# Attention phase: two heads of every block get their probabilities transposed on the TensorEngine instead of by DMA, with new item orders, PSUM placement and semaphore counts

A Trainium2 kernel in raw Bass, reviewed for correctness before it was run.

## The reference

~~~python
import numpy as np
import jax
import jax.numpy as jnp
def _softmax(x, axis=-1):
    return jax.nn.softmax(x, axis=axis)
def _gelu(x):
    return jax.nn.gelu(x, approximate=True)
def _silu(x):
    return jax.nn.silu(x)
def _sigmoid(x):
    return jax.nn.sigmoid(x)
def _layernorm(x, axis=-1, eps=1e-05):
    m = jnp.mean(x, axis=axis, keepdims=True)
    v = jnp.var(x, axis=axis, keepdims=True)
    return (x - m) / jnp.sqrt(v + eps)
def _scatter_add(tgt, idx, src, axis=0):
    return tgt.at[idx].add(src)
def _segment_sum(src, seg, n):
    return jax.ops.segment_sum(src, seg, n)
kernel_name = 'mk_macaron_d1_jaxref_r4_7d5bcb'
def setup_inputs(seed: int=0):
    np.random.seed(seed)
    _w = jnp.asarray
    def _L0_attn_setup():
        import jax, jax.numpy as jnp
        import numpy as np
        LOCAL_RADIUS = 127
        TOKENS_PER_BLOCK = 16
        NEG = -1000000000.0
        def _concat_3_blocks(x):
            p = jnp.pad(x, [(0, 0), (1, 1), (0, 0), (0, 0), (0, 0)])
            return jnp.concatenate([p[:, :-2], p[:, 1:-1], p[:, 2:]], axis=2)
        def _softmax_with_extra_logit(x, axis=-1):
            m = jnp.maximum(jax.lax.stop_gradient(x.max(axis, keepdims=True)), 0)
            unnorm = jnp.exp(x - m)
            denom = unnorm.sum(axis, keepdims=True) + jnp.exp(-m)
            return unnorm / denom
        key = jax.random.key(seed)
        ks = jax.random.split(key, 5)
        B, L, D, H, dh = (2, 1024, 256, 16, 64)
        return {'x': jax.random.normal(ks[0], (B, L, D), jnp.float32), 'Wq': jax.random.normal(ks[1], (D, H, dh), jnp.float32) * 0.02, 'Wk': jax.random.normal(ks[2], (D, H, dh), jnp.float32) * 0.02, 'Wv': jax.random.normal(ks[3], (D, H, dh), jnp.float32) * 0.02, 'Wo': jax.random.normal(ks[4], (H, dh, D), jnp.float32) * 0.02}
    _L0_attn_in = _L0_attn_setup()
    def _L0_ffn_setup():
        import jax, jax.numpy as jnp
        import numpy as np
        EPS = 1e-08
        def _ternary_linear(x, w):
            alpha = jnp.mean(jnp.abs(w))
            w_t = jnp.sign(w) * (jnp.abs(w) > 0.5 * alpha).astype(w.dtype)
            w_q = w + jax.lax.stop_gradient(w_t - w)
            d = x.shape[-1]
            rms = jnp.sqrt(jnp.sum(x * x, axis=-1, keepdims=True)) / jnp.sqrt(jnp.asarray(d, x.dtype))
            x_norm = x / (rms + EPS)
            return jnp.einsum('bsd,fd->bsf', x_norm, w_q)
        key = jax.random.key(seed)
        k1, k2, k3 = jax.random.split(key, 3)
        d_model, d_ff = (256, 1024)
        B, S = (4, 1024)
        x = jax.random.normal(k1, (B, S, d_model), dtype=jnp.float32)
        w_up = jax.random.normal(k2, (d_ff, d_model), dtype=jnp.float32) * 0.02
        w_down = jax.random.normal(k3, (d_model, d_ff), dtype=jnp.float32) * 0.02
        return {'x': x, 'w_up': w_up, 'w_down': w_down}
    _L0_ffn_in = _L0_ffn_setup()
    _d = {'L0_attn_x': _L0_attn_in['x'], 'L0_attn_Wq': _L0_attn_in['Wq'], 'L0_attn_Wk': _L0_attn_in['Wk'], 'L0_attn_Wv': _L0_attn_in['Wv'], 'L0_attn_Wo': _L0_attn_in['Wo'], 'L0_ffn_w_up': _L0_ffn_in['w_up'], 'L0_ffn_w_down': _L0_ffn_in['w_down']}
    _x0 = _d['L0_attn_x']
    _d['L0_attn_x'] = jax.random.normal(jax.random.fold_in(jax.random.key(seed), 1), (4, 2048, 256), dtype=_x0.dtype)
    del _x0
    return _d
def reference(L0_attn_x, L0_attn_Wq, L0_attn_Wk, L0_attn_Wv, L0_attn_Wo, L0_ffn_w_up, L0_ffn_w_down):
    def _L0_attn_ref(x, Wq, Wk, Wv, Wo):
        import jax, jax.numpy as jnp
        import numpy as np
        LOCAL_RADIUS = 127
        TOKENS_PER_BLOCK = 16
        NEG = -1000000000.0
        def _concat_3_blocks(x):
            p = jnp.pad(x, [(0, 0), (1, 1), (0, 0), (0, 0), (0, 0)])
            return jnp.concatenate([p[:, :-2], p[:, 1:-1], p[:, 2:]], axis=2)
        def _softmax_with_extra_logit(x, axis=-1):
            m = jnp.maximum(jax.lax.stop_gradient(x.max(axis, keepdims=True)), 0)
            unnorm = jnp.exp(x - m)
            denom = unnorm.sum(axis, keepdims=True) + jnp.exp(-m)
            return unnorm / denom
        B, L, D = x.shape
        H, dh = (Wq.shape[1], Wq.shape[2])
        bl = LOCAL_RADIUS + 1
        nb = L // bl
        G = L // TOKENS_PER_BLOCK
        q = jnp.einsum('bld,dhk->blhk', x, Wq) / jnp.sqrt(jnp.asarray(dh, x.dtype))
        k = jnp.einsum('bld,dhk->blhk', x, Wk)
        v = jnp.einsum('bld,dhk->blhk', x, Wv)
        block_ids = jnp.arange(L) // TOKENS_PER_BLOCK
        one_hot = jax.nn.one_hot(block_ids, G, dtype=x.dtype)
        g = jnp.einsum('bld,lg->bgd', x, one_hot)
        side_k = jnp.einsum('bgd,dhk->bghk', g, Wk)
        side_v = jnp.einsum('bgd,dhk->bghk', g, Wv)
        qb = q.reshape(B, nb, bl, H, dh)
        kb = _concat_3_blocks(k.reshape(B, nb, bl, H, dh))
        vb = _concat_3_blocks(v.reshape(B, nb, bl, H, dh))
        k_cat = jnp.concatenate([kb, jnp.broadcast_to(side_k[:, None], (B, nb, G, H, dh))], axis=2)
        v_cat = jnp.concatenate([vb, jnp.broadcast_to(side_v[:, None], (B, nb, G, H, dh))], axis=2)
        logits = jnp.einsum('bnqhd,bnkhd->bnhqk', qb, k_cat)
        q_idx = jnp.arange(bl)[:, None]
        k_idx = jnp.arange(3 * bl)[None, :]
        rel = k_idx - bl - q_idx
        b_idx = jnp.arange(nb)[:, None, None]
        k_pos = (b_idx - 1) * bl + k_idx
        valid = (jnp.abs(rel) <= LOCAL_RADIUS) & (k_pos >= 0) & (k_pos < L)
        local_bias = jnp.where(valid, 0.0, NEG).astype(logits.dtype)
        side_bias = jnp.zeros((nb, bl, G), logits.dtype)
        bias = jnp.concatenate([local_bias, side_bias], axis=-1)
        logits = logits + bias[None, :, None]
        probs = _softmax_with_extra_logit(logits, axis=-1)
        y = jnp.einsum('bnhqk,bnkhd->bnqhd', probs, v_cat)
        y = y.reshape(B, L, H, dh)
        return jnp.einsum('blhk,hkd->bld', y, Wo)
    def _L0_ffn_ref(x, w_up, w_down):
        import jax, jax.numpy as jnp
        import numpy as np
        EPS = 1e-08
        def _ternary_linear(x, w):
            alpha = jnp.mean(jnp.abs(w))
            w_t = jnp.sign(w) * (jnp.abs(w) > 0.5 * alpha).astype(w.dtype)
            w_q = w + jax.lax.stop_gradient(w_t - w)
            d = x.shape[-1]
            rms = jnp.sqrt(jnp.sum(x * x, axis=-1, keepdims=True)) / jnp.sqrt(jnp.asarray(d, x.dtype))
            x_norm = x / (rms + EPS)
            return jnp.einsum('bsd,fd->bsf', x_norm, w_q)
        h = jax.nn.gelu(_ternary_linear(x, w_up), approximate=False)
        return _ternary_linear(h, w_down)
    x = L0_attn_x
    x = x + 0.5 * _L0_ffn_ref(_layernorm(x, axis=-1), L0_ffn_w_up, L0_ffn_w_down)
    x = x + _L0_attn_ref(_layernorm(x, axis=-1), L0_attn_Wq, L0_attn_Wk, L0_attn_Wv, L0_attn_Wo)
    x = x + 0.5 * _L0_ffn_ref(_layernorm(x, axis=-1), L0_ffn_w_up, L0_ffn_w_down)
    return x
_drawn_inputs = setup_inputs
def setup_inputs(seed=0):
    import zlib
    import numpy as np
    out = dict(_drawn_inputs(seed))
    spreads = {}
    factors = {'L0_attn_Wq': 2.959, 'L0_attn_Wk': 3.139}
    for name, (base, spread) in spreads.items():
        noise = np.random.default_rng([zlib.crc32(name.encode()), seed]).standard_normal(out[name].shape)
        drawn = base * np.exp(spread * noise) if base else spread * noise
        out[name] = jnp.asarray(drawn.astype(out[name].dtype))
    for name, factor in factors.items():
        out[name] = (out[name] * factor).astype(out[name].dtype)
    return out
~~~

## The kernel before

This version passed the check below.

Parts that the change does not touch are left out, as marked.

~~~python
import concourse.bass as bass
import numpy as np
from concourse import mybir
from contextlib import ExitStack
F32 = mybir.dt.float32
F16 = mybir.dt.float16
BF16 = mybir.dt.bfloat16
I32 = mybir.dt.int32
U16 = mybir.dt.uint16
ALU = mybir.AluOpType
ACT = mybir.ActivationFunctionType
AX_X = mybir.AxisListType.X
AX_XY = mybir.AxisListType.XY
RMAX = bass.bass_isa.ReduceOp.max
RADD = bass.bass_isa.ReduceOp.add
P = 128
D = 256
KD = D // P
FF = 1024
NF = FF // P
H, DH = 16, 64
HD = H * DH
NPAIR = H // 2
BATCH, SEQ = 4, 2048
NBLK = BATCH * SEQ // P
BLK_PER_BATCH = SEQ // P
TB = 4
TOK = TB * P
NTILE = NBLK // TB
GROUP = 16
GPB = P // GROUP
LN_EPS = 1e-5
RMS_EPS = 1e-8
NEG = -1.0e30
FRONT, BEHIND = 1, 3
HI, LO = 0, 1
INNER, FIRST, LAST = 0, 1, 2
LEFT, SIDE_TILE, OWN, RIGHT = range(4)
PRELOADED = 2
class Persistent:
    def __init__(self, nc, ctx):
        def sb(name, shape, dt):
            return ctx.enter_context(nc.sbuf_tensor(name, shape, dt))
# ... lines 44 to 60 left out
def prepare(nc, w, x_in, wq, wk, wv, wo, w_up, w_down):
    with ExitStack() as ctx:
        def sb(name, shape, dt):
            return ctx.enter_context(nc.sbuf_tensor(name, shape, dt))
        def sem(name):
            return ctx.enter_context(nc.semaphore(name))
# ... lines 67 to 80 left out
        turned = [ctx.enter_context(nc.psum_tensor(f"turned{i}", [P, 4, P], F16)) for i in range(2)]
# ... lines 82 to 205 left out
def ffn_phase(nc, w, x_in=None, out=None):
    first = x_in is not None
    tag = "a" if first else "c"
    with ExitStack() as ctx:
        def sb(name, shape, dt):
            return ctx.enter_context(nc.sbuf_tensor(f"{name}_{tag}", shape, dt))
        def psum(name, shape, dt=F32):
            return ctx.enter_context(nc.psum_tensor(f"{name}_{tag}", shape, dt))
        def sem(name):
            return ctx.enter_context(nc.semaphore(f"{name}_{tag}"))
# ... lines 216 to 272 left out
        def _(sp):
# ... lines 274 to 287 left out
            if out is not None:
                dst = out.rearrange("b (n p) d -> p (b n) d", p=P)
                with sp.Fori(0, NTILE) as t:
                    sp.wait_ge(y_added, t * TB + TB)
                    separate(sp)
                    sp.dma_start(dst[:, bass.ds(t * TB, TB), :],
                                 w.x[:, bass.ds(t * TB + FRONT, TB), :]).then_inc(stored, 16)
                sp.wait_ge(stored, 16 * NTILE)
        @block.gpsimd
        def _(pool):
            nc.gpsimd.memset(ones[:], 1.0).then_inc(const_ready, 1)
            nc.gpsimd.memset(pow_exp[:, 0], -0.5).then_inc(const_ready, 1)
            nc.gpsimd.memset(pow_exp[:, 1:], 0.5).then_inc(const_ready, 1)
            pool.wait_ge(const_ready, 3)
            def rstd(t):
                pool.wait_ge(var_ready, t + 1)
                nc.gpsimd.tensor_tensor(pow_out[:], pow_in[:], pow_exp[:, 1:], ALU.pow).then_inc(rms_step, 1)
                pool.wait_ge(rms_step, 2 * t + 1)
                separate(pool)
                nc.gpsimd.tensor_scalar(rms_eps[:], pow_out[:, 0], RMS_EPS, None, ALU.mult).then_inc(rms_step, 1)
                pool.wait_ge(rms_step, 2 * t + 2)
                nc.gpsimd.tensor_tensor(rms[:], rms_eps[:], pow_out[:, 1], ALU.add).then_inc(rstd_ready, 1)
            def h_lo(t, b, c):
                pool.wait_ge(hhi_ready, t * 4 + c + 1)
                if not known(t) or t >= 2:
                    pool.wait_ge(down_done, (t - 1) * TB)
                f = slice(2 * c, 2 * c + 2)
                nc.gpsimd.tensor_tensor(hs[LO][b][:, f], h[:, f], hs[HI][b][:, f],
                                        ALU.subtract).then_inc(hlo_ready, 1)
            def step(t, b):
# ... lines 318 to 323 left out
                if earlier:
                    pool.wait_ge(var2_ready, t - 1)
                    nc.gpsimd.tensor_tensor(rstd2[:], var_eps2[:], pow_exp[:, 0], ALU.pow).then_inc(rstd2_ready, 1)
                if not known(t) or t + 1 < NTILE:
# ... lines 328 to 331 left out
                if not known(t) or 1 <= t <= NTILE:
                    pool.wait_ge(ms_ready, t)
                    nc.gpsimd.tensor_tensor(h_rms[:], ms[:], pow_exp[:, 1], ALU.pow).then_inc(h_rms_step, 1)
                    pool.wait_ge(h_rms_step, t)
                    separate(pool)
                    nc.gpsimd.tensor_scalar(h_rms_eps[:], h_rms[:], 2 * RMS_EPS, None, ALU.add).then_inc(h_rms_ready, 1)
                if earlier:
                    pool.wait_ge(xn2hi_ready, t - 1)
                    pool.wait_ge(g_done, t - 1)
                    nc.gpsimd.tensor_tensor(xn2s[LO][:], xn2[:], xn2s[HI][:], ALU.subtract).then_inc(xn2lo_ready, 1)
                if busy:
# ... lines 343 to 346 left out
        def _(dve):
# ... lines 348 to 352 left out
            def normalise_begin(t, b):
# ... lines 354 to 363 left out
                nc.vector.tensor_scalar(pow_in[:, 0], mv[:, :, 1], LN_EPS, None, ALU.add)
                nc.vector.tensor_scalar(pow_in[:, 1], mv[:, :, 1], 0.0, None, ALU.max).then_inc(var_ready, 1)
            def blk(t, c):
                return w.block(t * TB + c)
            def normalise_end(t):
                dve.wait_ge(rstd_ready, t + 1)
                step_of(nc.vector.reciprocal(in_scale[:], rms[:]))
                if not known(t) or t >= 1:
                    dve.wait_ge(turned, t * 2)
                for c in range(TB):
                    nc.vector.tensor_scalar(xn[:, c], blk(t, c), mv[:, c, 0:1], in_scale[:, c:c + 1],
# ... lines 375 to 389 left out
            def mean_square(t):
                dve.wait_ge(s_done, t + 1)
                nc.vector.tensor_scalar(ms[:], s_ps[:, :, 0], 4.0 / FF, None, ALU.mult).then_inc(ms_ready, 1)
            def output_scale(t):
                dve.wait_ge(h_rms_ready, t + 1)
# ... lines 395 to 400 left out
            def second_begin(t):
# ... lines 402 to 409 left out
                step_of(last)
                nc.vector.tensor_scalar(var_eps2[:], mv2[:, :, 1], LN_EPS, None, ALU.add).then_inc(var2_ready, 1)
            def second_end(t):
                dve.wait_ge(rstd2_ready, t + 1)
# ... lines 414 to 472 left out
        def _(pe):
            def turn(t):
                for k in range(KD):
                    if not known(t) or t >= 1:
                        pe.wait_ge(xlo_ready, t * 2)
                    for c in range(TB):
                        pe.wait_ge(xn_ready, t * TB + c + 1)
                        last = nc.tensor.transpose(xT_ps[:, k, c * P:(c + 1) * P], xn[:, c, k * P:(k + 1) * P],
                                                   w.ident32[:])
                    last.then_inc(turned, 1)
            def up(t, b, pair):
                if pair == 0:
# ... lines 485 to 502 left out
            def down(t, b, c):
# ... lines 504 to 513 left out
                last.then_inc(down_done, 1)
            def side(t):
                pe.wait_ge(xn2lo_ready, t + 2)
                pe.wait_ge(g_copied, t + 1)
# ... lines 518 to 542 left out
        @block.scalar
        def _(act):
            def x_hi(t, b):
                for k in range(KD):
                    act.wait_ge(turned, t * 2 + k + 1)
                    if not known(t) or t >= 2:
                        act.wait_ge(up_done, (t - 1) * NF)
                    nc.scalar.activation(xt[HI][b][:, k], xT_ps[:, k], ACT.Copy).then_inc(xhi_ready, 1)
            def hidden(t, b, pair):
                for f in (2 * pair, 2 * pair + 1):
                    act.wait_ge(up_done, t * NF + f + 1)
                    if not known(t) or t >= 1:
                        act.wait_ge(hlo_ready, t * 4 - 4 + pair + 1)
                    nc.scalar.activation(h[:, f], h_ps[f % 2][:], ACT.Gelu).then_inc(gelu_done, 1)
                both = slice(2 * pair, 2 * pair + 2)
                act.wait_ge(gelu_done, t * NF + 2 * pair + 2)
                if not known(t) or t >= 2:
                    act.wait_ge(down_done, (t - 1) * TB)
                nc.scalar.activation(hs[HI][b][:, both], h[:, both], ACT.Copy).then_inc(hhi_ready, 1)
                if not known(t) or t >= 1:
                    act.wait_ge(half_summed if pair < 2 else sqsum_ready, t)
                nc.scalar.activation(hsq[:, :, both].rearrange("p n f -> p f n"), h[:, both], ACT.Square).then_inc(sq_done, 1)
            def step(t, b):
                if known(t) and t == 0:
                    x_hi(0, 0)
                for pair in range(4):
                    if pair == 3 and (not known(t) or t + 1 < NTILE):
                        x_hi(t + 1, 1 - b)
                    if not known(t) or t < NTILE:
                        hidden(t, b, pair)
                    if pair == 1 and first and (not known(t) or t >= 2):
                        act.wait_ge(xn2_ready, (t - 1) * TB)
                        act.wait_ge(g_done, t - 1)
                        nc.scalar.activation(xn2s[HI][:], xn2[:], ACT.Copy).then_inc(xn2hi_ready, 1)
            tiles(act, step)
def attention_phase(nc, w):
    V1, Q0, XTR, Q1, K0, YT1, K1, OUTP, YT0, V0 = PLAIN = range(10)
    SK0, SK1, SV0, SV1 = range(10, 14)
    FIRST_ORDER = [SK1, V1, Q0, XTR, Q1, SV1, K0, YT1, K1, OUTP, YT0, V0]
    LAST_ORDER = [V1, Q0, XTR, Q1, K0, YT1, K1, SK0, OUTP, YT0, V0, SV0]
    PIECES = [[(V1, 0)], [(V1, 1)], [(Q0, 0)], [(Q0, 1)], [(XTR, 0), (Q1, 0)], [(Q1, 1)], [(K0, 0)], [(K0, 1), (YT1, 0)],
              [(K1, 0)], [(K1, 1)], [(OUTP, 0)], [(OUTP, 1)], [(OUTP, 2)], [(OUTP, 3)],
              [(YT0, 0), (V0, 0)], [(V0, 1)]]
    XTR_SLOT = 4
    FIRST_SIDE = {0: SK1, 5: SV1}
    LAST_SIDE = {9: SK0, 15: SV0}
    TURNS = (XTR, YT1, YT0)
    KEYS, QUERIES, VALUES = (K0, K1, SK0, SK1), (Q0, Q1), (V0, V1, SV0, SV1)
    SECOND = (K1, Q1, V1, SK1, SV1, YT1)
    N_PIECES = {k: 1 if k in TURNS else 4 if k == OUTP else 2 for k in range(14)}
    NI = len(PLAIN)
    RING = 4
    SIDE = RING
    U = RING * H
    ROUNDS = BLK_PER_BATCH // RING
    STATS_SLOT, NORM_SLOT = 12, 14
    SCORE_AHEAD, EXP_AHEAD, SPLIT_AHEAD, TURN_AHEAD, PV_LAG = 4, 3, 2, 1, 2
    NBUF = 4
    NPARTS = 8
    CLEARED = 1 + NBUF + NPARTS + 1 + 3
    PRE = [(XTR, 0), (K0, 0), (K1, 0), (XTR, 1), (V0, 0), (V1, 0), (K0, 1), (K1, 1), (V0, 1), (Q0, 0), (Q1, 0),
           (SV0, 0), (SK0, 0)]
    PRE_ORDER = [kind for kind, _ in PRE]
    PRE_ITEMS = len(PRE)
    with ExitStack() as ctx:
        def sb(name, shape, dt):
            return ctx.enter_context(nc.sbuf_tensor(name, shape, dt))
        def psum(name, shape, dt=F32):
            return ctx.enter_context(nc.psum_tensor(name, shape, dt))
        def sem(name):
            return ctx.enter_context(nc.semaphore(name))
# ... lines 614 to 636 left out
        class Events:
            def __init__(self, name, ahead=0):
                self.sem, self.ahead = sem(name), ahead
            def wait(self, eng, n):
                eng.wait_ge(self.sem, n + 1 + self.ahead)
        scores_done = Events("scores_done", 1)
        max_done = Events("max_done")
# ... lines 644 to 656 left out
        passed = sem("b_passed")
        block = ctx.enter_context(nc.Block())
        def separate(eng):
            eng.sem_inc(passed, 1)
        class At:
            def __init__(self, b, i):
                self.first, self.last = (isinstance(i, int) and i == 0), (isinstance(i, int) and i == ROUNDS - 1)
                self.round = b * ROUNDS + i
                self.heads = self.round * U
                self.eights = self.round * (U // NPARTS)
                self.halves = self.round * (2 * RING)
                self.blocks = self.round * RING
                sides = b * 4 + (0 if self.first else 2)
                self.items = self.round * (NI * RING) + (sides + PRE_ITEMS)
                self.his = self.round * ((NI - 1) * RING) + (sides + PRE_ITEMS)
                self.orders = [PLAIN] * RING
                if self.first:
                    self.orders = [FIRST_ORDER] + [PLAIN] * (RING - 1)
                if self.last:
                    self.orders = [PLAIN] * (RING - 1) + [LAST_ORDER]
            def offset(self, j, kind):
                if j < 0:
                    return PLAIN.index(kind) - NI
                return sum(len(o) for o in self.orders[:j]) + self.orders[j].index(kind)
            def item(self, j, kind):
                return self.items + self.offset(j, kind)
            def hi(self, j, kind):
                outputs = j + (kind in self.orders[j][self.orders[j].index(OUTP):]) if j >= 0 else 0
                return self.his + (self.offset(j, kind) - outputs)
            def before(self, j):
                return self.items + sum(len(o) for o in self.orders[:j])
            def place(self, j, kind):
                if kind in TURNS:
                    return y_ps[int(kind != YT0)], None
                prefix = LAST_ORDER if self.first else [*PLAIN]
                order = [*prefix, *(k for o in self.orders for k in o)]
                at = len(prefix) + self.offset(j, kind)
                banked = [n for n in range(at) if order[n] not in TURNS]
                before = sum(n >= len(prefix) for n in banked) if j >= 0 else -1
                return bank_of_item(len([k for k in PRE_ORDER if k not in TURNS]) + before), at - banked[-2]
        class End(At):
            def __init__(self):
                self.first = self.last = False
                self.heads, self.halves, self.blocks = NBLK * H, NBLK * 2, NBLK
                self.eights = NBLK * H // NPARTS
                self.items = PRE_ITEMS + 4 * BATCH + NI * NBLK
                self.his = PRE_ITEMS + 4 * BATCH + (NI - 1) * NBLK
        def bank_of_item(n):
            return item_ps[n % 2]
        def pre_bank(index):
            return y_ps[0] if PRE_ORDER[index] == XTR else \
                bank_of_item(sum(k not in TURNS for k in PRE_ORDER[:index]))
        def side_item(at, j, h):
            if at.first and j == 0:
                return FIRST_SIDE.get(h)
            if at.last and j == RING - 1:
                return LAST_SIDE.get(h)
            return None
        def finished(at, j, h):
            side = side_item(at, j, h)
            return [(j, k) for k, piece in PIECES[h] if piece == N_PIECES[k] - 1] + ([(j, side)] if side else [])
        def due(at, u):
            j, h = divmod(u, H)
            if u == 0:
                return [] if at.first else [(-1, k) for _, k in finished(at, -1, H - 1)]
            return finished(at, j, h - 1) if h else finished(at, j - 1, H - 1)
        def due_late(at, u):
            return finished(at, RING - 1, H - 1) if at.last and u == U - 1 else []
        def batches(eng, body):
            with eng.Fori(0, BATCH) as b:
# ... lines 727 to 730 left out
        def place_of(at, v):
# ... lines 732 to 735 left out
                return LAST
            return INNER
        def columns(place):
            return slice(P if place == FIRST else 0, 3 * P if place == LAST else 4 * P)
        def tiles_of(at, v):
            j, place = v // H, place_of(at, v)
            tiles = [(LEFT, (j - 1) % RING), (SIDE_TILE, SIDE), (OWN, j % RING), (RIGHT, (j + 1) % RING)]
            return [(t, slot) for t, slot in tiles if (t, place) not in ((LEFT, FIRST), (RIGHT, LAST))]
        def turn_count(at, v):
            return (at.eights + v // NPARTS + 2) * 16
        def half(v):
            return (v % H) // (H // 2)
        @block.sync
        def _(sp):
            def turn_probs(at, v):
                plo_done.wait(sp, at.heads + v)
                separate(sp)
                pv_done.wait(sp, at.heads + v - NBUF)
                separate(sp)
                sp.dma_start_transpose(pt[v % NBUF][:], parts_of[v % NPARTS][:].rearrange("p s n -> p (s n)")
                                       ).then_inc(turned[v % NPARTS], 16)
            def body(at, b):
                for u in range(U):
                    turn_probs(at, u + TURN_AHEAD)
            sp.wait_ge(cleared, CLEARED)
            for n in range(NPARTS):
                sp.dma_start_transpose(pt[n % NBUF][:], parts_of[n][:].rearrange("p s n -> p (s n)")).then_inc(turned[n], 16)
                sp.wait_ge(turned[n], 16)
            for v in range(TURN_AHEAD):
                turn_probs(At(0, 0), v)
            batches(sp, body)
            end = End()
            for n in range(NPARTS):
                sp.wait_ge(turned[n], turn_count(end, n if n < TURN_AHEAD else n - NPARTS))
        @block.gpsimd
        def _(pool):
            nc.gpsimd.memset(minus_half[:], -0.5).then_inc(half_set, 1)
            pool.wait_ge(half_set, 1)
            def inverse_deviation(n):
                pool.wait_ge(var_done, n + 1)
                nc.gpsimd.tensor_tensor(rstd[:], var_eps[:], minus_half[:], ALU.pow).then_inc(rstd_done, 1)
            def split_low(at, v):
                cols = columns(place_of(at, v))
                phi_done.wait(pool, at.heads + v)
                nc.gpsimd.tensor_tensor(parts_of[v % NPARTS][:, LO, cols], probs[v % NBUF][:, cols],
                                        parts_of[v % NPARTS][:, HI, cols], ALU.subtract).then_inc(plo_done.sem, 1)
            def body(at, b):
                for u in range(U):
                    j, h = divmod(u, H)
                    split_low(at, u + SPLIT_AHEAD)
                    if h == STATS_SLOT + 1:
                        inverse_deviation(at.blocks + j + 3)
            inverse_deviation(0)
# ... lines 789 to 802 left out
        def _(pe):
            def parts(out, left, right, tiles, n):
# ... lines 805 to 808 left out
                return last
            def bank_free(index, gap):
                pe.wait_ge(lo_done, index - (gap - 1))
            def project(kind, bank, source, pieces=(0, 1)):
                c = int(kind in SECOND)
                if kind not in VALUES:
# ... lines 815 to 821 left out
                    cols = slice(512 * c, 512 * c + 512)
                    last = parts(bank[:], source, lambda k, s: w.wqkv[2][:, s, k, cols], pieces, KD)
                if 1 in pieces:
                    last.then_inc(item_done, 1)
            def turn_x(bank, n):
                pe.wait_ge(xn_done, n + 1)
                for k in range(KD):
                    last = nc.tensor.transpose(bank[:, k * P:(k + 1) * P], xn[:, k * P:(k + 1) * P], w.ident32[:])
                last.then_inc(item_done, 1)
            def turn_y(h, e):
                bank = y_ps[h]
                y_done.wait(pe, e)
                for r in range(4):
                    last = nc.tensor.transpose(bank[:, r * P:(r + 1) * P], y[h][:, r * P:(r + 1) * P], w.ident32[:])
                last.then_inc(item_done, 1)
            def project_out(bank, turned_y, pieces=(0, 1, 2, 3)):
                if 2 in pieces:
                    pe.wait_ge(lo_done, turned_y + 1)
                per = NPAIR // 4
                last = parts(bank[:, 0:D], lambda k, s: yt[:, s, k, :], lambda k, s: w.wo[:, s, k, :],
                             range(per * pieces[0], per * (pieces[-1] + 1)), NPAIR)
                if 3 in pieces:
                    last.then_inc(item_done, 1)
            def block_source(n):
                return lambda k, s: xt[n % 2][:, k, s, :]
            def scores(at, v):
                j, h = divmod(v, H)
                pair, place = h // 2, place_of(at, v)
                if v >= NBUF:
                    exp_done.wait(pe, at.heads + v + 1 - NBUF)
                if h == 0 and v:
                    pe.wait_ge(lo_done, at.item(j - 1, SK0 if place == FIRST else K0) + 1)
                if h == H // 2:
                    pe.wait_ge(lo_done, at.item(j, SK1) + 1 if place == FIRST else at.item(j - 1, K1) + 1)
                cols = slice(pair * P, (pair + 1) * P)
                todo, started = tiles_of(at, v), False
# ... lines 858 to 867 left out
                        odd = nc.tensor.matmul(score_ps[v % NBUF + 1][:, t * P:(t + n) * P],
                                               qs[DH:P, j % 2, q_part, cols], kr[DH:P, slot:slot + n, k_part, cols],
                                               start=not started, stop=ends, skip_group_check=True)
                        started = True
                even.then_inc(scores_done.sem, 1)
                odd.then_inc(scores_done.sem, 1)
            def values(at, v):
                j, h = divmod(v, H)
                if h == 0:
                    pe.wait_ge(lo_done, at.before(j))
                if h == H // 2:
                    pe.wait_ge(lo_done, at.item(j, YT1) + 1)
                pe.wait_ge(turned[v % NPARTS], turn_count(at, v))
                out = y_ps[half(v)][:, (h % 8) * DH:(h % 8 + 1) * DH]
                passes = [(t, slot, a, b) for t, slot in tiles_of(at, v) for a, b in ((HI, HI), (HI, LO), (LO, HI))]
                for n, (t, slot, a, b) in enumerate(passes):
                    last = nc.tensor.matmul(out, pt[v % NBUF][:, 4 * a + t, :],
                                            vr[:, slot, b, h * DH:(h + 1) * DH],
                                            start=(n == 0), stop=(n == len(passes) - 1))
                last.then_inc(pv_done.sem, 1)
            def side_source(b):
                return lambda k, s: w.g[:, k, s, bass.ts(b, P)]
            def block_item(at, b, j, kind, pieces):
                index = at.item(j, kind)
                bank, gap = at.place(j, kind)
                if kind == XTR:
                    y_done.wait(pe, at.halves + 2 * j - 1)
                    turn_x(bank, at.blocks + j + 2)
                    return
                if kind == YT0:
                    turn_y(0, at.halves + 2 * j)
                    return
                if kind == YT1:
                    pe.wait_ge(lo_done, at.item(j, XTR) + 1)
                    turn_y(1, at.halves + 2 * j - 1)
                    return
                if 0 in pieces:
                    bank_free(index, gap)
                if kind == OUTP:
                    project_out(bank, at.item(j, YT1), pieces)
                elif kind in (SK0, SV0):
                    project(kind, bank, side_source(b + 1), pieces)
                elif kind in (SK1, SV1):
                    project(kind, bank, side_source(b), pieces)
                else:
                    if kind == K0 and 0 in pieces:
                        pe.wait_ge(lo_done, at.item(j, XTR) + 1)
                    project(kind, bank, block_source(j if kind in (K0, K1, V0) else j + 1), pieces)
            for index, (kind, n) in enumerate(PRE):
# ... lines 917 to 920 left out
                if len(earlier) > 1:
                    bank_free(index, index - earlier[-2])
                pe.wait_ge(lo_done, PRE.index((XTR, n)) + 1)
                project(kind, pre_bank(index), side_source(0) if kind in (SK0, SV0) else block_source(n))
            def body(at, b):
                for u in range(U):
# ... lines 927 to 932 left out
                    for kind, piece in PIECES[h]:
                        if kind not in TURNS:
                            block_item(at, b, j, kind, (piece,))
                    if h == XTR_SLOT:
                        block_item(at, b, j, XTR, (0,))
                    if side in (SK0, SV0, SV1):
                        block_item(at, b, j, side, (0, 1))
                    values(at, u - PV_LAG)
                    for kind, piece in PIECES[h]:
                        if kind in (YT0, YT1):
                            block_item(at, b, j, kind, (piece,))
            pe.wait_ge(cleared, CLEARED)
            pe.wait_ge(y_cleared, 1)
            pe.wait_ge(lo_done, PRE_ITEMS)
            pe.sem_inc(pv_done.sem, NBUF + 1 - PV_LAG)
            pe.sem_inc(scores_done.sem, 1)
            for v in range(0, SCORE_AHEAD, 2):
                scores(At(0, 0), v)
            batches(pe, body)
            end = End()
            values(end, -2)
            values(end, -1)
            turn_y(1, end.halves - 1)
            pe.wait_ge(lo_done, end.items)
            project_out(item_ps[0], end.items)
        def destination(kind, part, xt_parity, slot):
            c = int(kind in SECOND)
            if kind == XTR:
                return xt[xt_parity][:, :, part, :]
            if kind in KEYS:
                return kr[:, slot, part, 512 * c:512 * c + 512]
            if kind in QUERIES:
                return qs[:, slot, part, 512 * c:512 * c + 512]
            if kind in VALUES:
                return vr[:, slot, part, 512 * c:512 * c + 512]
            return yt[:, part, 4 * c:4 * c + 4, :]
        def result(kind, bank):
            if kind == XTR:
                return bank[:, 0:KD * P].rearrange("p (k n) -> p k n", k=KD)
            return bank[:].rearrange("p (c n) -> p c n", c=4) if kind in (YT0, YT1) else bank[:]
        def ring_slot(j, kind):
            if kind in QUERIES:
                return (j + 1) % 2
            return SIDE if kind in (SK0, SK1, SV0, SV1) else (j + (1 if kind == V1 else 2)) % RING
        @block.scalar
        def _(act):
            def high(kind, index, bank, xt_parity, slot, waits=()):
                act.wait_ge(item_done, index + 1)
                for s, n in waits:
                    act.wait_ge(s, n)
                dst, src = destination(kind, HI, xt_parity, slot), result(kind, bank)
                nc.scalar.activation(dst, src, ACT.Copy).then_inc(hi_done, 1)
            for index, (kind, n) in enumerate(PRE):
                waits = [(cleared, CLEARED)] if kind == SV0 else []
                high(kind, index, pre_bank(index), n % 2, SIDE if kind in (SV0, SK0) else n, waits)
            def item(at, j, kind):
                if kind == OUTP:
                    return
                waits = []
                if kind in (Q0, Q1, K0, K1, SK1):
                    waits = [(scores_done.sem, at.heads + H * j + scores_done.ahead)]
                if kind == SK0:
                    waits = [(scores_done.sem, at.heads + H * j + H // 2 + scores_done.ahead)]
                if kind == V0:
                    waits = [(pv_done.sem, at.heads + H * j + pv_done.ahead)]
                if kind == SV0:
                    waits = [(pv_done.sem, at.heads + (H * j + H // 2) + pv_done.ahead)]
                if kind == SV1:
                    waits = [(pv_done.sem, at.heads + pv_done.ahead)]
                high(kind, at.item(j, kind), at.place(j, kind)[0], j % 2, ring_slot(j, kind), waits)
            def exponentials(at, v):
                j, h = divmod(v, H)
                max_done.wait(act, at.heads + v)
                cols = columns(place_of(at, v))
                separate(act)
                plo_done.wait(act, at.heads + v - NBUF)
                separate(act)
                nc.scalar.activation(probs[v % NBUF][:, cols], score_ps[v % NBUF][:, cols], ACT.Exp, bias=bias[:, j % 2, h:h + 1],
                                     scale=-1.0, accum_out=sums[:, j % 2, h:h + 1]).then_inc(exp_done.sem, 1)
                if h % 8 == 7:
                    eight = slice(h - 7, h + 1)
                    nc.scalar.activation(extra[:, j % 2, eight], bias[:, j % 2, eight],
                                         ACT.Exp).then_inc(extra_done.sem, 1)
            def split_high(at, v):
                cols = columns(place_of(at, v))
                exp_done.wait(act, at.heads + v)
                separate(act)
                act.wait_ge(turned[v % NPARTS], turn_count(at, v - NPARTS))
                separate(act)
                nc.scalar.activation(parts_of[v % NPARTS][:, HI, cols], probs[v % NBUF][:, cols],
                                     ACT.Copy).then_inc(phi_done.sem, 1)
            def body(at, b):
                for u in range(U):
                    split_high(at, u + SPLIT_AHEAD)
# ... lines 1027 to 1040 left out
        def _(dve):
# ... lines 1042 to 1045 left out
            def step_done():
                dve.wait_ge(dve_step, count["base"] + count["n"])
            def low(kind, hi_index, bank, xt_parity, slot):
                dve.wait_ge(hi_done, hi_index + 1)
                dst, hi = (destination(kind, part, xt_parity, slot) for part in (LO, HI))
                src = result(kind, bank)
                nc.vector.tensor_tensor(dst, src, hi, ALU.subtract).then_inc(lo_done, 1)
            def largest(at, v):
                j, h = divmod(v, H)
                cols = columns(place_of(at, v))
                scores_done.wait(dve, at.heads + v)
                separate(dve)
                nc.vector.tensor_tensor_reduce(out=score_ps[v % NBUF][:, cols], in0=score_ps[v % NBUF][:, cols],
                                               in1=w.mask[:, cols], scale=w.neg_qk_scale[:], scalar=0.0, op0=ALU.add,
                                               op1=ALU.min, accum_out=bias[:, j % 2, h:h + 1]).then_inc(max_done.sem, 1)
            def add_out(index, n, bank):
                dve.wait_ge(item_done, index + 1)
                nc.vector.scalar_tensor_tensor(out=w.block(n), in0=bank[:, 0:D], scalar=w.vo_scale[:],
                                               in1=w.block(n), op0=ALU.mult, op1=ALU.add).then_inc(lo_done, 1)
            def moments(n):
                mark(nc.vector.bn_stats(stats[:], w.block(n)))
# ... lines 1067 to 1070 left out
            def add_eps():
                step_done()
                nc.vector.tensor_scalar(var_eps[:], mv[:, 1:2], LN_EPS, None, ALU.add).then_inc(var_done, 1)
            def statistics(n):
                moments(n)
                mean_variance()
                add_eps()
            def normalise_x(n, items_before):
                dve.wait_ge(rstd_done, n + 1)
                if items_before is not None:
                    dve.wait_ge(item_done, items_before)
                nc.vector.tensor_scalar(xn[:], w.block(n), mv[:, 0:1], rstd[:], ALU.subtract,
                                        ALU.mult).then_inc(xn_done, 1)
            def denominators(at, v):
                j, h = divmod(v, H)
                eight = slice(h - 7, h + 1)
                extra_done.wait(dve, at.halves + 2 * j + half(v))
                mark(nc.vector.tensor_tensor(denom[:], sums[:, j % 2, eight], extra[:, j % 2, eight], ALU.add))
            def invert_denominators():
                step_done()
                mark(nc.vector.reciprocal(rden[:], denom[:]))
            def normalise_y(at, v, items_before):
                step_done()
                pv_done.wait(dve, at.heads + v)
                dve.wait_ge(item_done, items_before)
                nc.vector.tensor_tensor(y[half(v)][:].rearrange("p (h e) -> p h e", h=8),
                                        y_ps[half(v)][:].rearrange("p (h e) -> p h e", h=8),
                                        rden[:].unsqueeze(2).broadcast_to([P, 8, DH]),
                                        ALU.mult).then_inc(y_done.sem, 1)
            nc.vector.memset(y_ps[1][:], 0.0).then_inc(y_cleared, 1)
            statistics(0)
            normalise_x(0, None)
            for index, (kind, n) in enumerate(PRE):
                low(kind, index, pre_bank(index), n % 2, SIDE if kind in (SV0, SK0) else n)
                if kind == XTR:
                    statistics(n + 1)
                    normalise_x(n + 1, index + 1)
            def item(at, j, kind):
                if kind == OUTP:
                    add_out(at.item(j, kind), at.blocks + j - 1, at.place(j, kind)[0])
# ... lines 1111 to 1113 left out
            PER_ROUND = RING * (2 + 2 * 2)
# ... lines 1115 to 1149 left out
_INS = ["L0_attn_x", "L0_attn_Wq", "L0_attn_Wk", "L0_attn_Wv", "L0_attn_Wo", "L0_ffn_w_up", "L0_ffn_w_down"]
# ... lines 1151 to 1157 left out
def kernel(**inputs):
# ... lines 1159 to 1162 left out
    for name in _INS:
        a = np.ascontiguousarray(inputs[name])
        arrays[f"in_{name}"] = a
        args.append(nc.dram_tensor(f"in_{name}", a.shape, mybir.dt.from_np(a.dtype), kind="ExternalInput").ap())
    args.append(nc.dram_tensor("out_x", (BATCH, SEQ, D), F32, kind="ExternalOutput").ap())
# ... lines 1168 to 1171 left out
~~~

## The change

The change takes heads 1 and 12 of each block off the split-then-DMA-transpose path. TensorE transposes their fp32 probabilities into a free PSUM bank (`y_ps[0]` for `PT1`, the bank of `V0` for `PT12`). The existing high/low item machinery then writes the two 16-bit halves straight into `pt`. The counts for `phi_done`, `plo_done` and `turned` are rewritten to count only the 14 heads per block that still use DMA.

~~~diff
--- before.py
+++ after.py
@@ -575,22 +575,26 @@
                         act.wait_ge(g_done, t - 1)
                         nc.scalar.activation(xn2s[HI][:], xn2[:], ACT.Copy).then_inc(xn2hi_ready, 1)
             tiles(act, step)
 def attention_phase(nc, w):
-    V1, Q0, XTR, Q1, K0, YT1, K1, OUTP, YT0, V0 = PLAIN = range(10)
-    SK0, SK1, SV0, SV1 = range(10, 14)
-    FIRST_ORDER = [SK1, V1, Q0, XTR, Q1, SV1, K0, YT1, K1, OUTP, YT0, V0]
-    LAST_ORDER = [V1, Q0, XTR, Q1, K0, YT1, K1, SK0, OUTP, YT0, V0, SV0]
-    PIECES = [[(V1, 0)], [(V1, 1)], [(Q0, 0)], [(Q0, 1)], [(XTR, 0), (Q1, 0)], [(Q1, 1)], [(K0, 0)], [(K0, 1), (YT1, 0)],
-              [(K1, 0)], [(K1, 1)], [(OUTP, 0)], [(OUTP, 1)], [(OUTP, 2)], [(OUTP, 3)],
+    PT1, V1, Q0, XTR, Q1, K0, YT1, K1, PT12, OUTP, YT0, V0 = PLAIN = range(12)
+    SK0, SK1, SV0, SV1 = range(12, 16)
+    FIRST_ORDER = [SK1, PT1, V1, Q0, XTR, Q1, SV1, K0, YT1, K1, PT12, OUTP, YT0, V0]
+    LAST_ORDER = [PT1, V1, Q0, XTR, Q1, K0, YT1, K1, SK0, PT12, OUTP, YT0, V0, SV0]
+    PIECES = [[(V1, 0), (PT1, 0)], [(V1, 1)], [(Q0, 0)], [(Q0, 1)], [(XTR, 0), (Q1, 0)], [(Q1, 1)], [(K0, 0)], [(K0, 1), (YT1, 0)],
+              [(K1, 0)], [(K1, 1)], [(OUTP, 0)], [(OUTP, 1), (PT12, 0)],
+              [(OUTP, 2)], [(OUTP, 3)],
               [(YT0, 0), (V0, 0)], [(V0, 1)]]
     XTR_SLOT = 4
     FIRST_SIDE = {0: SK1, 5: SV1}
     LAST_SIDE = {9: SK0, 15: SV0}
-    TURNS = (XTR, YT1, YT0)
+    BY_PE = {1: PT1, 12: PT12}
+    TURNS = (XTR, YT1, YT0, PT1, PT12)
     KEYS, QUERIES, VALUES = (K0, K1, SK0, SK1), (Q0, Q1), (V0, V1, SV0, SV1)
     SECOND = (K1, Q1, V1, SK1, SV1, YT1)
-    N_PIECES = {k: 1 if k in TURNS else 4 if k == OUTP else 2 for k in range(14)}
+    N_PIECES = {k: 1 if k in TURNS else 4 if k == OUTP else 2 for k in range(16)}
+    TURNED_HEAD = {kind: h for h, kind in BY_PE.items()}
+    PROBS_TURNS = tuple(BY_PE.values())
     NI = len(PLAIN)
     RING = 4
     SIDE = RING
     U = RING * H
@@ -662,9 +666,9 @@
             def __init__(self, b, i):
                 self.first, self.last = (isinstance(i, int) and i == 0), (isinstance(i, int) and i == ROUNDS - 1)
                 self.round = b * ROUNDS + i
                 self.heads = self.round * U
-                self.eights = self.round * (U // NPARTS)
+                self.splits = self.round * (RING * (H - len(BY_PE)))
                 self.halves = self.round * (2 * RING)
                 self.blocks = self.round * RING
                 sides = b * 4 + (0 if self.first else 2)
                 self.items = self.round * (NI * RING) + (sides + PRE_ITEMS)
@@ -685,10 +689,12 @@
                 return self.his + (self.offset(j, kind) - outputs)
             def before(self, j):
                 return self.items + sum(len(o) for o in self.orders[:j])
             def place(self, j, kind):
+                if kind == PT12:
+                    return self.place(j, V0)
                 if kind in TURNS:
-                    return y_ps[int(kind != YT0)], None
+                    return y_ps[int(kind in (XTR, YT1))], None
                 prefix = LAST_ORDER if self.first else [*PLAIN]
                 order = [*prefix, *(k for o in self.orders for k in o)]
                 at = len(prefix) + self.offset(j, kind)
                 banked = [n for n in range(at) if order[n] not in TURNS]
@@ -697,9 +703,9 @@
         class End(At):
             def __init__(self):
                 self.first = self.last = False
                 self.heads, self.halves, self.blocks = NBLK * H, NBLK * 2, NBLK
-                self.eights = NBLK * H // NPARTS
+                self.splits = NBLK * (H - len(BY_PE))
                 self.items = PRE_ITEMS + 4 * BATCH + NI * NBLK
                 self.his = PRE_ITEMS + 4 * BATCH + (NI - 1) * NBLK
         def bank_of_item(n):
             return item_ps[n % 2]
@@ -713,9 +719,12 @@
                 return LAST_SIDE.get(h)
             return None
         def finished(at, j, h):
             side = side_item(at, j, h)
-            return [(j, k) for k, piece in PIECES[h] if piece == N_PIECES[k] - 1] + ([(j, side)] if side else [])
+            pieces = [(j, k) for k, piece in PIECES[h] if piece == N_PIECES[k] - 1]
+            if side == SK1:
+                return [(j, side), *pieces]
+            return pieces + ([(j, side)] if side else [])
         def due(at, u):
             j, h = divmod(u, H)
             if u == 0:
                 return [] if at.first else [(-1, k) for _, k in finished(at, -1, H - 1)]
@@ -741,15 +750,23 @@
             j, place = v // H, place_of(at, v)
             tiles = [(LEFT, (j - 1) % RING), (SIDE_TILE, SIDE), (OWN, j % RING), (RIGHT, (j + 1) % RING)]
             return [(t, slot) for t, slot in tiles if (t, place) not in ((LEFT, FIRST), (RIGHT, LAST))]
         def turn_count(at, v):
-            return (at.eights + v // NPARTS + 2) * 16
+            j, h = divmod(v, H)
+            n = v % NPARTS
+            each = sum(k not in BY_PE for k in range(n, H, NPARTS))
+            return (at.blocks * each + j * each + sum(k not in BY_PE for k in range(n, h + 1, NPARTS)) + 1) * 16
+        def by_dma(at, v):
+            j, h = divmod(v, H)
+            return at.splits + j * (H - len(BY_PE)) + sum(k not in BY_PE for k in range(h))
         def half(v):
             return (v % H) // (H // 2)
         @block.sync
         def _(sp):
             def turn_probs(at, v):
-                plo_done.wait(sp, at.heads + v)
+                if v % H in BY_PE:
+                    return
+                plo_done.wait(sp, by_dma(at, v))
                 separate(sp)
                 pv_done.wait(sp, at.heads + v - NBUF)
                 separate(sp)
                 sp.dma_start_transpose(pt[v % NBUF][:], parts_of[v % NPARTS][:].rearrange("p s n -> p (s n)")
@@ -765,19 +782,21 @@
                 turn_probs(At(0, 0), v)
             batches(sp, body)
             end = End()
             for n in range(NPARTS):
-                sp.wait_ge(turned[n], turn_count(end, n if n < TURN_AHEAD else n - NPARTS))
+                sp.wait_ge(turned[n], turn_count(end, n - NPARTS))
         @block.gpsimd
         def _(pool):
             nc.gpsimd.memset(minus_half[:], -0.5).then_inc(half_set, 1)
             pool.wait_ge(half_set, 1)
             def inverse_deviation(n):
                 pool.wait_ge(var_done, n + 1)
                 nc.gpsimd.tensor_tensor(rstd[:], var_eps[:], minus_half[:], ALU.pow).then_inc(rstd_done, 1)
             def split_low(at, v):
+                if v % H in BY_PE:
+                    return
                 cols = columns(place_of(at, v))
-                phi_done.wait(pool, at.heads + v)
+                phi_done.wait(pool, by_dma(at, v))
                 nc.gpsimd.tensor_tensor(parts_of[v % NPARTS][:, LO, cols], probs[v % NBUF][:, cols],
                                         parts_of[v % NPARTS][:, HI, cols], ALU.subtract).then_inc(plo_done.sem, 1)
             def body(at, b):
                 for u in range(U):
@@ -827,8 +846,14 @@
                 pe.wait_ge(xn_done, n + 1)
                 for k in range(KD):
                     last = nc.tensor.transpose(bank[:, k * P:(k + 1) * P], xn[:, k * P:(k + 1) * P], w.ident32[:])
                 last.then_inc(item_done, 1)
+            def turn_probs(at, v, bank):
+                exp_done.wait(pe, at.heads + v)
+                for t in range(4):
+                    last = nc.tensor.transpose(bank[:, t * P:(t + 1) * P], probs[v % NBUF][:, t * P:(t + 1) * P],
+                                               w.ident32[:])
+                last.then_inc(item_done, 1)
             def turn_y(h, e):
                 bank = y_ps[h]
                 y_done.wait(pe, e)
                 for r in range(4):
@@ -873,12 +898,15 @@
                 odd.then_inc(scores_done.sem, 1)
             def values(at, v):
                 j, h = divmod(v, H)
                 if h == 0:
-                    pe.wait_ge(lo_done, at.before(j))
+                    pe.wait_ge(lo_done, at.item(j, PT1) + 1)
                 if h == H // 2:
                     pe.wait_ge(lo_done, at.item(j, YT1) + 1)
-                pe.wait_ge(turned[v % NPARTS], turn_count(at, v))
+                if h in BY_PE:
+                    pe.wait_ge(lo_done, at.item(j, BY_PE[h]) + 1)
+                else:
+                    pe.wait_ge(turned[v % NPARTS], turn_count(at, v))
                 out = y_ps[half(v)][:, (h % 8) * DH:(h % 8 + 1) * DH]
                 passes = [(t, slot, a, b) for t, slot in tiles_of(at, v) for a, b in ((HI, HI), (HI, LO), (LO, HI))]
                 for n, (t, slot, a, b) in enumerate(passes):
                     last = nc.tensor.matmul(out, pt[v % NBUF][:, 4 * a + t, :],
@@ -893,17 +921,28 @@
                 if kind == XTR:
                     y_done.wait(pe, at.halves + 2 * j - 1)
                     turn_x(bank, at.blocks + j + 2)
                     return
+                if kind == PT1:
+                    pe.wait_ge(lo_done, at.item(j - 1, YT0) + 1)
+                    turn_probs(at, H * j + 1, bank)
+                    return
+                if kind == PT12:
+                    pe.wait_ge(lo_done, at.item(j, PT12))
+                    turn_probs(at, H * j + 12, bank)
+                    return
                 if kind == YT0:
                     turn_y(0, at.halves + 2 * j)
                     return
                 if kind == YT1:
                     pe.wait_ge(lo_done, at.item(j, XTR) + 1)
                     turn_y(1, at.halves + 2 * j - 1)
                     return
                 if 0 in pieces:
-                    bank_free(index, gap)
+                    if kind == V0:
+                        pe.wait_ge(lo_done, at.item(j, PT12) + 1)
+                    else:
+                        bank_free(index, gap)
                 if kind == OUTP:
                     project_out(bank, at.item(j, YT1), pieces)
                 elif kind in (SK0, SV0):
                     project(kind, bank, side_source(b + 1), pieces)
@@ -938,9 +977,9 @@
                     if side in (SK0, SV0, SV1):
                         block_item(at, b, j, side, (0, 1))
                     values(at, u - PV_LAG)
                     for kind, piece in PIECES[h]:
-                        if kind in (YT0, YT1):
+                        if kind in (YT0, YT1, *PROBS_TURNS):
                             block_item(at, b, j, kind, (piece,))
             pe.wait_ge(cleared, CLEARED)
             pe.wait_ge(y_cleared, 1)
             pe.wait_ge(lo_done, PRE_ITEMS)
@@ -958,8 +997,10 @@
         def destination(kind, part, xt_parity, slot):
             c = int(kind in SECOND)
             if kind == XTR:
                 return xt[xt_parity][:, :, part, :]
+            if kind in PROBS_TURNS:
+                return pt[TURNED_HEAD[kind] % NBUF][:, 4 * part:4 * part + 4, :]
             if kind in KEYS:
                 return kr[:, slot, part, 512 * c:512 * c + 512]
             if kind in QUERIES:
                 return qs[:, slot, part, 512 * c:512 * c + 512]
@@ -968,9 +1009,9 @@
             return yt[:, part, 4 * c:4 * c + 4, :]
         def result(kind, bank):
             if kind == XTR:
                 return bank[:, 0:KD * P].rearrange("p (k n) -> p k n", k=KD)
-            return bank[:].rearrange("p (c n) -> p c n", c=4) if kind in (YT0, YT1) else bank[:]
+            return bank[:].rearrange("p (c n) -> p c n", c=4) if kind in (YT0, YT1, *PROBS_TURNS) else bank[:]
         def ring_slot(j, kind):
             if kind in QUERIES:
                 return (j + 1) % 2
             return SIDE if kind in (SK0, SK1, SV0, SV1) else (j + (1 if kind == V1 else 2)) % RING
@@ -998,23 +1039,31 @@
                 if kind == SV0:
                     waits = [(pv_done.sem, at.heads + (H * j + H // 2) + pv_done.ahead)]
                 if kind == SV1:
                     waits = [(pv_done.sem, at.heads + pv_done.ahead)]
+                if kind in PROBS_TURNS:
+                    waits = [(pv_done.sem, at.heads + H * j + TURNED_HEAD[kind] - NBUF + 1 + pv_done.ahead)]
                 high(kind, at.item(j, kind), at.place(j, kind)[0], j % 2, ring_slot(j, kind), waits)
             def exponentials(at, v):
                 j, h = divmod(v, H)
                 max_done.wait(act, at.heads + v)
                 cols = columns(place_of(at, v))
                 separate(act)
-                plo_done.wait(act, at.heads + v - NBUF)
+                j_before, h_before = divmod(v - NBUF, H)
+                if h_before in BY_PE:
+                    act.wait_ge(item_done, at.item(j_before, BY_PE[h_before]) + 1)
+                else:
+                    plo_done.wait(act, by_dma(at, v - NBUF))
                 separate(act)
                 nc.scalar.activation(probs[v % NBUF][:, cols], score_ps[v % NBUF][:, cols], ACT.Exp, bias=bias[:, j % 2, h:h + 1],
                                      scale=-1.0, accum_out=sums[:, j % 2, h:h + 1]).then_inc(exp_done.sem, 1)
                 if h % 8 == 7:
                     eight = slice(h - 7, h + 1)
                     nc.scalar.activation(extra[:, j % 2, eight], bias[:, j % 2, eight],
                                          ACT.Exp).then_inc(extra_done.sem, 1)
             def split_high(at, v):
+                if v % H in BY_PE:
+                    return
                 cols = columns(place_of(at, v))
                 exp_done.wait(act, at.heads + v)
                 separate(act)
                 act.wait_ge(turned[v % NPARTS], turn_count(at, v - NPARTS))
~~~

## The check

The check is the build for the chip, then a run in the instruction-level simulator with its race detector on. The run must end, and the outputs must be finite and agree with the reference within bounds. The ways it can end:

A. it passes
B. a data race: two accesses to the same memory (SBUF, PSUM or DRAM) that nothing orders, a PSUM bank conflict among them
C. a semaphore race: a wait that different increments can meet, or an increment or clear that is not ordered with a wait and can change what the wait sees
D. deadlock or hang: instructions wait on each other for ever, whether the build finds the cycle, the simulator stops, or the run times out
E. NaN or inf turns up in an output or on the way
F. wrong values: finite, but they differ from the reference by more than the check allows
G. a read of memory that was never written or still holds another tile's data, or an access out of bounds
H. the build refuses the kernel: no space, an operand or instruction that the hardware rules do not allow, or a check of the builder such as low-precision accumulation
I. the chip stops the program with an error

## The review, before the run

**Item order.** PE completes PT1 (h0), V1, Q0, XTR, Q1, K0, YT1, K1, PT12 (h11), OUTP, YT0, V0, which matches `PLAIN`. `finished` puts SK1 before PT1, as `FIRST_ORDER` does. SK0 at h9 precedes PT12, as in `LAST_ORDER`. `NI` is 12 everywhere, `End` included. Banked items per round stay even (28 or 30), so `bank_of_item` parity holds.

**`y_ps[0]`.** PT1 waits `at.item(j - 1, YT0) + 1`. Across a batch edge the index lands on the last block's V0, which `due_late` serves, so the wait is stronger and not a deadlock. Head 0's `values` waits for PT1's low half before overwriting the bank. Safe.

**V0's bank.** PT12 waits for every earlier item, so K1 (or SK0) has been read out. V0 waits `at.item(j, PT12) + 1`. OUTP sits in the other bank. Safe.

**`pt`.** PT1's high copy waits for values(16j-3), the last reader of `pt[1]`; PT12's waits for values(16j+8), the last reader of `pt[0]`. The next DMA into each buffer waits on `pv_done` of the PE-turned head. In the first trip, values(-2) waits `turned[6]`, and SP's serial prelude puts the DMAs into `pt[1]` before that. Safe.

**`probs`.** `exponentials` waits `item_done` after a PE-turned head and `by_dma` otherwise. At the start, v=0 waits for `item_done` 10 of 13, and v=1..3 give -3, -2, -1 as before. Safe.

**Counts.** Each block makes 14 phi and 14 plo increments, matching `by_dma`. For n=1 and n=4 `each` is 1, otherwise 2. Head 9 waits for the previous block's head 9 before reusing `parts_of[1]`; head 4 does the same for `parts_of[4]`. Safe.

**Layout and numerics.** `bank[:, t*P:(t+1)*P]` holds key by query, and the `4 * part` halves match `4 * a + t`. The hi/lo split is the same arithmetic after the transpose.

**Unwritten columns.** PE transposes all four tiles, but a FIRST block writes only `P:4P` of `probs`. In batch 0, `probs[1][:, 0:P]` needs a clear. `CLEARED` has an `NBUF` term that probably covers `probs`, but the memsets are not shown. `values` skips that tile, so only an on-the-way check could object.

**Least trusted: SP's closing wait.** `turn_probs(at, u + TURN_AHEAD)` still runs with `TURN_AHEAD` 1, so the last trip (u=63) issues a DMA for v=64. Since 64 % 16 = 0, it is not skipped. It reads `parts_of[0]`, writes `pt[0]` and adds 16 to `turned[0]`.

The total on `turned[0]` is one prelude DMA, 128 real heads and this one: 130·16 = 2080. The old closing wait used `n if n < TURN_AHEAD else n - NPARTS` and asked for 130·16.

The new wait is `turn_count(end, n - NPARTS)`. For n=0 that is j=-1, h=8: 64·2 - 2 + 2 + 1 = 129, so 2064. Head 56's DMA already meets it. No later `values` or `split_high` covers v=64, so nothing waits for the last transfer.

The Trainium skill (DMA: Bandwidth & Descriptors) says only the full completion count shows that all data has landed. An engine barrier at the end of the block therefore does not order this DMA. When the phase exits, its semaphores and SBUF are released and the second `ffn_phase` takes the SBUF over.

The increment of `turned[0]` is then unordered with any clear or reuse of that semaphore. The accesses to `pt[0]` and `parts_of[0]` are unordered with the next phase's writes. In simulated time the transfer probably lands early, so values would be right, but an ordering-based detector should object. The semaphore's release precedes the memory's reuse, so the semaphore complaint likely comes first, with a data race next.

Chances: A 0.14, B 0.31, C 0.40, D 0.04, E 0.05, F 0.02, G 0.02, H 0.01, I 0.01.

Forecast: C

## The result

The version failed with a data race.

~~~text
RaceCondition: Single-core race (core 0)
WRITE(h_squared_c) without proper synchronization with prior op READ(probs_split0) that updates turned_back0 to 2080, but this WRITE only waited on turned_back0 >= 2064. The prior op is SDMA packets on HWDGE queue of SP (qSPDynamicHW) engines 0,1,2,3,4,5,6,7,8,9,10,11,12,13,14,15 (#925 on engine 0).
Prior Instruction I-4152 :  SP DmaTransposeAnt out=[dt.float16@probsT0_set:[[1024, 128], [128, 8], [1, 128]]] in=[dt.float16@probs_split0_set:[[1024, 128], [1, 1024]]] tile_src_rows=16 tile_src_cols=128  update:S[turned_back0]+=16
Current Instruction I-19887 : ACT Activation out=[dt.float32@h_squared_c_set:[[4608, 128], [1, 2], [9, 512]]] in=[dt.float32@h_c_set:[[4096, 128], [1, 1024]], 0, 1, 0] func=ActivationFunctionType.Square  update:S[sq_done_c]++1
~~~

## The repair

A later version passed the same check. Against the failing version:

~~~diff
--- before.py
+++ after.py
@@ -777,19 +777,19 @@
             sp.wait_ge(cleared, CLEARED)
             for n in range(NPARTS):
                 sp.dma_start_transpose(pt[n % NBUF][:], parts_of[n][:].rearrange("p s n -> p (s n)")).then_inc(turned[n], 16)
                 sp.wait_ge(turned[n], 16)
             for v in range(TURN_AHEAD):
                 turn_probs(At(0, 0), v)
             batches(sp, body)
             end = End()
             for n in range(NPARTS):
-                sp.wait_ge(turned[n], turn_count(end, n - NPARTS))
+                sp.wait_ge(turned[n], turn_count(end, n if n < TURN_AHEAD else n - NPARTS))
         @block.gpsimd
         def _(pool):
             nc.gpsimd.memset(minus_half[:], -0.5).then_inc(half_set, 1)
             pool.wait_ge(half_set, 1)
             def inverse_deviation(n):
                 pool.wait_ge(var_done, n + 1)
                 nc.gpsimd.tensor_tensor(rstd[:], var_eps[:], minus_half[:], ALU.pow).then_inc(rstd_done, 1)
             def split_low(at, v):
                 if v % H in BY_PE:
~~~

## Why

**The fault.** The cause is SP's new closing wait, `sp.wait_ge(turned[n], turn_count(end, n - NPARTS))`. For `n = 0` it asks for one DMA fewer than SP has issued on that semaphore.

SP runs one transpose ahead. With `TURN_AHEAD` at 1, the call `turn_probs(at, u + TURN_AHEAD)` in the trip `u = 63` of the last round issues a DMA for `v = 64`, a head that does not exist. The new early return does not drop it, because `64 % H` is 0 and `BY_PE` holds only 1 and 12.

**Count of `turned[0]`.** It receives one prelude DMA, then heads 0 and 8 of all 64 blocks (128), then the extra one. That makes 130 DMAs, or 130·16 = 2080.

**What was waited for.** `turn_count(end, -8)` has `j = -1`, `h = 8` and `each = 2`. It gives (64·2 − 2 + 2 + 1)·16 = 129·16 = 2064. The version before asked for (128 + 0 + 2)·16 = 2080.

These are the two numbers of the message: the prior op "updates turned_back0 to 2080", and the later write "only waited on turned_back0 >= 2064". The count identifies the prior op as the 130th DMA on this semaphore, the one for `v = 64`.

**How it becomes a data race.** No later `values` or `split_high` waits for the transfer. The attention phase ends with it unjoined, its `ExitStack` gives the SBUF back, and the second `ffn_phase` (tag `c`) allocates over it. ACT's `Square` into `hsq` (`h_squared_c`) then writes bytes that the DMA reads as `parts_of[0]` (`probs_split0`), and nothing orders the two.

**The repair.** It changes one expression, to `n if n < TURN_AHEAD else n - NPARTS`. For `n = 0` this gives `turn_count(end, 0)` = (128 + 0 + 1 + 1)·16 = 2080, so SP holds the phase open until the extra DMA has completed.

That cures the race: the missing completion is now waited for before the memory changes hands. The other seven values do not change and were already exact. They are 65·16 = 1040 for `n = 1` and `n = 4`, and 129·16 = 2064 for the rest. The remaining lines of the repair hunk are context. The rest of the change stays as it was and passes the check.

Not issuing the DMA for `v = 64` would also remove the cause (not run).

**Not settled.**
- Through which wait ACT came to know 2064. `split_high` for `v = 64`, PE's `values` for head 8 of the last block and SP's closing wait all ask for that number.
- Whether a phase `c` access also overlaps the DMA's write to `pt[0]` (`probsT0`). The run reports one pair only.
- Whether any value would have come out wrong.

## On a chip

The missing order is real on a chip: the Trainium skill (DMA: Bandwidth & Descriptors) says that only the full completion count shows that all data has landed. The reported pair does no harm by itself, since the result of the extra transpose is never used, but the same DMA also writes `pt[0]`, and a late landing could overwrite whatever phase `c` keeps there. The same page puts a DMA's fixed cost at about 2 µs, so it would probably land in time; no run on a chip is shown.

## The review in hindsight

The review named the cause exactly: the extra DMA for `v = 64`, 2080 issued against 2064 waited for, and the memory passing to the second `ffn_phase`. It chose C all the same and put B second.

The step that went wrong is "The semaphore's release precedes the memory's reuse, so the semaphore complaint likely comes first". It assumed that release leads to a clear of `turned[0]`, or to reuse of its number, in a way the detector would flag. No printed line clears that semaphore, and no printed line of `ffn_phase` is known to take its number.

A semaphore race as option C describes it needs a second increment, a clear or a wait that conflicts. On `turned[0]` the printed code has only SP's DMA increments and `wait_ge` waits for at most 2064, and the late increment could not satisfy any of those waits wrongly. The memory side had firmer ground: both phases take their SBUF tensors through an `ExitStack`, and the unjoined DMA reads and writes two of those tensors. Weighing which conflicting pair was visible in the code would have favoured B.

## What to carry to other kernels

When a producer loop runs ahead of its consumers, count every DMA it issues, the surplus of the last trip included, and compare the total per semaphore with the closing wait. A rewritten count formula needs this check at the end of the phase as well as in the steady loop, because a transfer whose result nobody uses still reads and writes memory that the next phase may take over. When the missing order is found, name the failure by the conflicting pair that the code shows; here that was memory reused across phases.
